# A change to a kernel

A Trainium2 kernel in Tile. Each change is traced through the code before it is run; then its result is given, and at the end why.

## The reference

~~~python
import numpy as np
import jax
import jax.numpy as jnp
def _softmax(x, axis=-1):
    return jax.nn.softmax(x, axis=axis)
def _gelu(x):
    return jax.nn.gelu(x, approximate=True)
def _silu(x):
    return jax.nn.silu(x)
def _sigmoid(x):
    return jax.nn.sigmoid(x)
def _layernorm(x, axis=-1, eps=1e-05):
    m = jnp.mean(x, axis=axis, keepdims=True)
    v = jnp.var(x, axis=axis, keepdims=True)
    return (x - m) / jnp.sqrt(v + eps)
def _scatter_add(tgt, idx, src, axis=0):
    return tgt.at[idx].add(src)
def _segment_sum(src, seg, n):
    return jax.ops.segment_sum(src, seg, n)
kernel_name = 'mk_sandwich_d1_jaxref_r4_75e187'
def setup_inputs(seed: int=0):
    np.random.seed(seed)
    _w = jnp.asarray
    def _L0_attn_setup():
        import jax, jax.numpy as jnp
        import numpy as np
        EMBED = 1024
        HEADS = 16
        HEAD_DIM = EMBED // HEADS
        ROT = 64
        B, S = (1, 512)
        MASK_VAL = -1000000000.0
        def _rotate_every_two(x):
            r = jnp.stack((x[..., 1::2], x[..., ::2]), axis=-1)
            return r.reshape(x.shape)
        def _fixed_pos_embedding(seq_len, rot_dim):
            inv_freq = 1.0 / 10000.0 ** (jnp.arange(0, rot_dim, 2, dtype=jnp.float32) / rot_dim)
            t = jnp.arange(seq_len, dtype=jnp.float32)
            sinusoid = jnp.einsum('i,j->ij', t, inv_freq)
            return (jnp.sin(sinusoid), jnp.cos(sinusoid))
        def _apply_rotary(x, sin, cos):
            sin = jnp.repeat(sin[None, :, None, :], 2, axis=3)
            cos = jnp.repeat(cos[None, :, None, :], 2, axis=3)
            return x * cos + _rotate_every_two(x) * sin
        key = jax.random.key(seed)
        ks = jax.random.split(key, 5)
        sc = 0.02
        return {'hidden_states': jax.random.normal(ks[0], (B, S, EMBED), jnp.float32), 'Wq': jax.random.normal(ks[1], (EMBED, EMBED), jnp.float32) * sc, 'Wk': jax.random.normal(ks[2], (EMBED, EMBED), jnp.float32) * sc, 'Wv': jax.random.normal(ks[3], (EMBED, EMBED), jnp.float32) * sc, 'Wo': jax.random.normal(ks[4], (EMBED, EMBED), jnp.float32) * sc}
    _L0_attn_in = _L0_attn_setup()
    def _L0_ffn_setup():
        import jax, jax.numpy as jnp
        import numpy as np
        LORA_RANK = 16
        LORA_ALPHA = 16
        LORA_SCALE = LORA_ALPHA / LORA_RANK
        key = jax.random.key(seed)
        k1, k2, k3, k4, k5 = jax.random.split(key, 5)
        B, S, D_IN, D_OUT, N_LORA, R = (8, 512, 1024, 1024, 3, LORA_RANK)
        std = 1.0 / np.sqrt(D_IN)
        x = jax.random.normal(k1, (B, S, D_IN), dtype=jnp.float32)
        weight = jax.random.truncated_normal(k2, -3.0, 3.0, (D_OUT, D_IN), dtype=jnp.float32) * std
        bias = jax.random.normal(k3, (D_OUT,), dtype=jnp.float32) * 0.01
        lora_A = jax.random.normal(k4, (N_LORA, R, D_IN), dtype=jnp.float32) * std
        lora_B = jax.random.normal(k5, (N_LORA, D_OUT, R), dtype=jnp.float32) * 0.02
        lora_start_indices = jnp.arange(4, dtype=jnp.int64) * 2
        return {'x': x, 'weight': weight, 'bias': bias, 'lora_A': lora_A, 'lora_B': lora_B, 'lora_start_indices': lora_start_indices}
    _L0_ffn_in = _L0_ffn_setup()
    _d = {'L0_attn_hidden_states': _L0_attn_in['hidden_states'], 'L0_attn_Wq': _L0_attn_in['Wq'], 'L0_attn_Wk': _L0_attn_in['Wk'], 'L0_attn_Wv': _L0_attn_in['Wv'], 'L0_attn_Wo': _L0_attn_in['Wo'], 'L0_ffn_weight': _L0_ffn_in['weight'], 'L0_ffn_bias': _L0_ffn_in['bias'], 'L0_ffn_lora_A': _L0_ffn_in['lora_A'], 'L0_ffn_lora_B': _L0_ffn_in['lora_B'], 'L0_ffn_lora_start_indices': _L0_ffn_in['lora_start_indices']}
    _x0 = _d['L0_attn_hidden_states']
    _d['L0_attn_hidden_states'] = jax.random.normal(jax.random.fold_in(jax.random.key(seed), 1), (8, 512, 1024), dtype=_x0.dtype)
    del _x0
    return _d
def reference(L0_attn_hidden_states, L0_attn_Wq, L0_attn_Wk, L0_attn_Wv, L0_attn_Wo, L0_ffn_weight, L0_ffn_bias, L0_ffn_lora_A, L0_ffn_lora_B, L0_ffn_lora_start_indices):
    def _L0_attn_ref(hidden_states, Wq, Wk, Wv, Wo):
        import jax, jax.numpy as jnp
        import numpy as np
        EMBED = 1024
        HEADS = 16
        HEAD_DIM = EMBED // HEADS
        ROT = 64
        B, S = (1, 512)
        MASK_VAL = -1000000000.0
        def _rotate_every_two(x):
            r = jnp.stack((x[..., 1::2], x[..., ::2]), axis=-1)
            return r.reshape(x.shape)
        def _fixed_pos_embedding(seq_len, rot_dim):
            inv_freq = 1.0 / 10000.0 ** (jnp.arange(0, rot_dim, 2, dtype=jnp.float32) / rot_dim)
            t = jnp.arange(seq_len, dtype=jnp.float32)
            sinusoid = jnp.einsum('i,j->ij', t, inv_freq)
            return (jnp.sin(sinusoid), jnp.cos(sinusoid))
        def _apply_rotary(x, sin, cos):
            sin = jnp.repeat(sin[None, :, None, :], 2, axis=3)
            cos = jnp.repeat(cos[None, :, None, :], 2, axis=3)
            return x * cos + _rotate_every_two(x) * sin
        b, s, e = hidden_states.shape
        q = (hidden_states @ Wq).reshape(b, s, HEADS, HEAD_DIM)
        k = (hidden_states @ Wk).reshape(b, s, HEADS, HEAD_DIM)
        v = (hidden_states @ Wv).reshape(b, s, HEADS, HEAD_DIM)
        sin, cos = _fixed_pos_embedding(s, ROT)
        q = jnp.concatenate([_apply_rotary(q[..., :ROT], sin, cos), q[..., ROT:]], axis=-1)
        k = jnp.concatenate([_apply_rotary(k[..., :ROT], sin, cos), k[..., ROT:]], axis=-1)
        q = q.transpose(0, 2, 1, 3)
        k = k.transpose(0, 2, 1, 3)
        v = v.transpose(0, 2, 1, 3)
        logits = jnp.einsum('bhqd,bhkd->bhqk', q, k)
        causal = jnp.tril(jnp.ones((s, s), dtype=bool))[None, None]
        logits = jnp.where(causal, logits, MASK_VAL)
        logits = logits / jnp.sqrt(jnp.float32(HEAD_DIM))
        attn = jax.nn.softmax(logits, axis=-1)
        out = jnp.einsum('bhqk,bhkd->bhqd', attn, v)
        out = out.transpose(0, 2, 1, 3).reshape(b, s, e)
        return out @ Wo
    def _L0_ffn_ref(x, weight, bias, lora_A, lora_B, lora_start_indices):
        import jax, jax.numpy as jnp
        import numpy as np
        LORA_RANK = 16
        LORA_ALPHA = 16
        LORA_SCALE = LORA_ALPHA / LORA_RANK
        y = jnp.einsum('bsd,od->bso', x, weight) + bias
        B = x.shape[0]
        seg = jnp.searchsorted(lora_start_indices, jnp.arange(B), side='right') - 1
        adapter_idx = jnp.clip(seg - 1, 0, lora_A.shape[0] - 1)
        A = lora_A[adapter_idx]
        Bw = lora_B[adapter_idx]
        lo = jnp.einsum('bsr,bor->bso', jnp.einsum('bsd,brd->bsr', x, A), Bw) * LORA_SCALE
        use_lora = (seg > 0)[:, None, None]
        return y + jnp.where(use_lora, lo, jnp.zeros((), dtype=y.dtype))
    x = L0_attn_hidden_states
    x = x + _layernorm(_L0_attn_ref(_layernorm(x, axis=-1), L0_attn_Wq, L0_attn_Wk, L0_attn_Wv, L0_attn_Wo), axis=-1)
    x = x + _layernorm(_L0_ffn_ref(_layernorm(x, axis=-1), L0_ffn_weight, L0_ffn_bias, L0_ffn_lora_A, L0_ffn_lora_B, L0_ffn_lora_start_indices), axis=-1)
    return x
_drawn_inputs = setup_inputs
def setup_inputs(seed=0):
    import zlib
    import numpy as np
    out = dict(_drawn_inputs(seed))
    spreads = {}
    factors = {'L0_ffn_bias': 8.0}
    for name, (base, spread) in spreads.items():
        noise = np.random.default_rng([zlib.crc32(name.encode()), seed]).standard_normal(out[name].shape)
        drawn = base * np.exp(spread * noise) if base else spread * noise
        out[name] = jnp.asarray(drawn.astype(out[name].dtype))
    for name, factor in factors.items():
        out[name] = (out[name] * factor).astype(out[name].dtype)
    return out
~~~

## The kernel

This version passes the check below. Parts that the changes do not touch are left out, as marked.

~~~python
from collections import defaultdict
from contextlib import ExitStack
import concourse.bass as bass
import concourse.tile as tile
from concourse import mybir
from concourse.bass import ts
from concourse.masks import make_identity
from concourse._compat import with_exitstack
F32 = mybir.dt.float32
I32 = mybir.dt.int32
AF = mybir.ActivationFunctionType
ALU = mybir.AluOpType
PSUM = bass.MemoryType.PSUM
DRAM = bass.MemoryType.DRAM
P = 128
B, S, E = 8, 512, 1024
HEADS, HD = 16, 64
NT = S // P
NK = E // P
NH = NK // 2
HT = S // 2
NG = 2
HALF = 512
NLORA, RANK = 3, 16
NR = NLORA * RANK
EPS = 1e-5
MASK_VAL = -1e9
ALL = slice(None)
PRODUCTS = [
# ... lines 30 to 37 left out
NP = len(PRODUCTS)
GROUPS = {
# ... lines 40 to 47 left out
ORDER = ["P1", "P2", "P4", "P5", "P7", "P6", "P3"]
LAST = ["P1", "P6", "P5", "P7", "P2", "P4", "P3"]
SUB = 256
SUBS = {
# ... lines 52 to 59 left out
SLOTS = ["P6", "P1", "P3", "P5", "P4", "P7", "P2"]
QK = {"P1": "A", "P2": "B", "P6": "D", "P7": "E", "P4": "F", "P5": "D", "P3": "E"}
ACCS = {"a": 1, "b": 2, "c": 2, "d": 1}
SLOT_L = {"L11": 0, "L12": 1, "S3": 2, "L22": 3, "S1": 4, "S2": 5, "S4": 6}
SLOT_R = {"R11": 0, "R21": 1, "T3": 2, "R22": 3, "T1": 4, "T2": 5, "T4": 6}
SUM_R = ((4, 2, 0), (5, 3, 4), (6, 1, 5), (2, 3, 2))
SUM_L = ((4, 2, 3, ALU.add), (5, 4, 0, ALU.subtract), (2, 0, 2, ALU.subtract), (6, 1, 5, ALU.subtract))
LORA = {
    "P2": (0, (0, 1, 6)), "P3": (0, (2, 3, 7)), "P7": (1, (2, 3, 7)), "P4": (1, (4, 5, 8)),
}
LORA_SUB = {"P2": (0, 0), "P3": (0, 1), "P7": (1, 1), "P4": (1, 2)}
class Product:
    def __init__(self, nc, pool, tmp, shape, name, mm, dest):
        self.nc, self.pool, self.tmp, self.shape, self.name = nc, pool, tmp, shape, name
        self.mm, self.dest = mm, dest
        self.acc, self.t = {}, {}
    def product(self, n):
        a = PRODUCTS[n][2]
        first = a not in self.acc
        if first:
            self.acc[a] = self.pool.tile(self.shape, F32, tag="acc", name=f"acc{a}_{self.name}")
        self.mm(self.acc[a], n, first)
    def _tmp(self, n):
        self.t[n] = self.tmp.tile(self.shape, F32, tag=n, name=f"{n}_{self.name}")
        return self.t[n]
# ... lines 85 to 116 left out
):
    nc = tc.nc
    ctx.enter_context(tc.manual_schedule())
    const = ctx.enter_context(tc.tile_pool(name="const", bufs=1))
    dram = ctx.enter_context(tc.tile_pool(name="dram", bufs=1, space=DRAM))
    ident = const.tile([P, P], F32, name="ident")
    make_identity(nc, ident)
    eps = const.tile([P, 1], F32, name="eps")
    nc.gpsimd.memset(eps, EPS)
    eps_sd = const.tile([P, 1], F32, name="eps_sd")
    attn = [dram.tile([P, NG, 2, 7, 2, P], F32, name=f"attn_{b}") for b in range(B)]
    x1d = [dram.tile([P, NT, E], F32, name=f"x1_{b}") for b in range(B)]
    x1t = [dram.tile([P, NT, NK, P], F32, name=f"x1t_{b}") for b in range(B)]
    htd = [dram.tile([P, S], F32, name=f"ht_{b}") for b in range(B)]
    vd = [dram.tile([P, NT, E], F32, name=f"vd_{b}") for b in range(B)]
    xop = [dram.tile([P, 49, 2, 2, P], F32, name=f"xop_{n}") for n in range(B // 2)]
    wop_d = [dram.tile([P, 49, 2, 2, P], F32, name=f"wqk_{g}") for g in range(NG)]
    events = defaultdict(list)
    def run(tick, filler):
# ... lines 136 to 143 left out
        for e in evs:
            if not isinstance(e, tuple):
                e()
            elif e[0] == "post":
                e[1](next(got))
    def at(tick, fn, kind=None):
        events[tick].append((kind, fn) if kind else fn)
    def run_rest():
        for k in sorted(events):
            run(k, None)
        assert not events, sorted(events)
    N2 = len(GROUPS) * NP
    env = {}
    LW = {"wv": {}, "wo": {}, "wf": {}}
    RX = {}
    C = {}
    hts = {}
    role = {n: i for i, n in enumerate(("R11", "R21", "R12", "R22", "T1", "T2", "T4"))}
    def load_left(pool, src, name, n, tag):
        i, j = int(n[1]) - 1, int(n[2]) - 1
        t = LW[name]["S3" if n == "L21" else n] = pool.tile(
            [P, 7, 2, SUB], F32, tag=tag, name=f"{name}_{n}"
        )
        nc.sync.dma_start(out=t[:, 0:4], in_=src[i, j])
    def sub_left(name, n, step, eng):
        t = LW[name][n]
        out, x, y, op = SUM_L[step]
        eng.tensor_tensor(t[:, out], t[:, x], t[:, y], op=op)
    def sum_left(pool, name, n, tag, part, eng):
        W = LW[name]
        x, y, op = {
            "S1": ("S3", "L22", ALU.add), "S3": ("L11", "S3", ALU.subtract),
            "S2": ("S1", "L11", ALU.subtract), "S4": ("L12", "S2", ALU.subtract),
        }[n]
        if n not in W:
            W[n] = pool.tile([P, 7, 2, SUB], F32, tag=tag, name=f"{name}_{n}")
        c = slice(2 * part, min(2 * part + 2, 7))
        eng.tensor_tensor(W[n][:, c], W[x][:, c], W[y][:, c], op=op)
    def open_right(pool, q, n):
        RX[q, n] = pool.tile([P, 7, 2, P], F32, tag=f"g{role[n]}", name=f"{n}_{q}")
    def load_right(pool, q, n):
        g, h = int(n[1]) - 1, int(n[2]) - 1
        open_right(pool, q, n)
        if q < B:
            nc.sync.dma_start(out=RX[q, n], in_=attn[q][:, g, h])
            return
        src = x1t[q - B]
        nc.sync.dma_start(
            out=RX[q, n][:, 0:4].rearrange("p (t k) c n -> p t (k c n)", t=2),
            in_=src[:, 2 * h : 2 * h + 2, ts(g, NH), :].rearrange("p t k n -> p t (k n)"),
        )
    def sub_right(q, n, eng):
        t = RX[q, n]
        for out, x, y in SUM_R:
            eng.tensor_tensor(t[:, out], t[:, x], t[:, y], op=ALU.subtract)
    def sum_right(pool, q, n, eng, part=slice(0, 3)):
        x, y = {"T1": ("R12", "R11"), "T2": ("R22", "T1"), "T4": ("R21", "T2"), "T3": ("R22", "R12")}[n]
        if (q, n) in RX:
            pass
        elif n == "T3":
            RX[q, n] = RX[q, "R12"]
        else:
            open_right(pool, q, n)
        for c in (slice(0, 2), slice(2, 4), slice(4, 7))[part]:
            eng.tensor_tensor(RX[q, n][:, c], RX[q, x][:, c], RX[q, y][:, c], op=ALU.subtract)
    def next_roles():
        old = dict(role)
        for new, was in (("R11", "R11"), ("R21", "R21"), ("R12", "T4"), ("R22", "T1"),
                         ("T1", "R12"), ("T2", "T2"), ("T4", "R22")):
            role[new] = old[was]
    def open_c(q, tag):
        C[q, tag] = env["cp"].tile(
            [P, 2, HALF], F32, tag=tag, bufs=env["cbufs"] if tag[0] == "c" else 1, name=f"{tag}_{q}"
        )
    class Group:
        def __init__(self, q, g):
            self.q, self.name = q, f"{q}_{g}"
            self.L, self.R, self.tag = GROUPS[g]
            self.W = LW["wv" if q < 0 else "wo" if q < B else "wf"]
            self.lora = LORA.get(g) if q >= B else None
            self.acc, self.t, self.opened = {}, {}, False
        def product(self, p):
            l, r, a = SUBS[p]
            first = a not in self.acc
            if first:
                self.acc[a] = env["acc"].tile(
                    [P, SUB], F32, tag=a, bufs=ACCS[a], name=f"acc{a}_{self.name}"
                )
            acc = self.acc[a]
# ... lines 233 to 246 left out
        def dest(self, i, j):
            if not self.opened:
                self.opened = True
                open_c(self.q, self.tag)
            return C[self.q, self.tag][:, j, ts(i, SUB)]
        def drain(self, p):
            acc, t = self.acc, self.t
            add = lambda out, x, a: nc.vector.tensor_tensor(out, acc[a], x, op=ALU.add)
            if p == "P1":
                for n, k in (("p1", 1), ("u2", 2)):
                    t[n] = env["tmp"].tile([P, SUB], F32, tag=n, bufs=k, name=f"{n}_{self.name}")
# ... lines 258 to 267 left out
    def combine(q, out, x, y, eng):
        for j in (ALL,) if eng is nc.vector else (0, 1):
            eng.tensor_tensor(C[q, out][:, j], C[q, x][:, j], C[q, y][:, j], op=ALU.add)
    COMBINE = (
# ... lines 272 to 276 left out
    def products(q0, count, order):
        cur, before, todo = None, None, None
        def fill(q, g, p):
            nonlocal cur, before, todo
            if p == 0:
                before = cur
                cur = Group(q, order(q)[g]) if q < q0 + count else None
            name = SLOTS[p]
            group = before if name == "P3" else cur
            if group:
                group.product(name)
            if todo:
                todo[0].drain(todo[1])
            todo = (group, name) if group else None
        for n in range(count * N2 + 4):
            q, m = divmod(n, N2)
            g, p = divmod(m, NP)
            run(n, lambda q=q, g=g, p=p: fill(q0 + q, g, p))
    ln = {}
    def stats(key, srcs, step):
        small = env["small"]
        if step == 0:
            ln[key] = small.tile([P, 2, 6], F32, tag="bnst", name=f"bn_{key}")
        if step < 2:
            nc.vector.bn_stats(ln[key][:, step, :], srcs[step])
        if step == 1:
            mv = small.tile([P, 2], F32, tag="mv", name=f"mv_{key}")
            nc.vector.bn_aggr(mv, ln[key])
            ln[key] = mv
        if step == 2:
            mv = ln[key]
            sd = small.tile([P, 1], F32, tag="sd", name=f"sd_{key}")
            nc.scalar.activation(sd, mv[:, 1:2], AF.Sqrt, bias=eps, scale=1.0)
            ln[key] = mv, sd
        if step == 3:
            mv, sd = ln[key]
            rs = small.tile([P, 1], F32, tag="rstd", name=f"rstd_{key}")
            nc.vector.reciprocal(rs, sd)
            nb = small.tile([P, 1], F32, tag="nb", name=f"nb_{key}")
            nc.vector.tensor_scalar(nb, mv[:, 0:1], rs, -1.0, op0=ALU.mult, op1=ALU.mult)
            ln[key] = rs, nb
    def norm(key, dst, src):
        rs, nb = ln[key]
        nc.scalar.activation(dst, src, AF.Identity, bias=nb, scale=rs)
    stay, operands, early, psum = ExitStack(), ExitStack(), ExitStack(), ExitStack()
    right = lambda to, name, bufs=1: to.enter_context(
        tc.tile_pool(name=name, bufs=bufs, side="right")
    )
    env.update(
        cbufs=1, small=right(stay, "small0", 4), cp=right(stay, "cp0"), tmp=right(stay, "tmp0")
    )
    gvp, wvp, wvl = (right(operands, name) for name in ("gv", "wv", "wvl"))
    ps_p = env["acc"] = psum.enter_context(tc.tile_pool(name="ps_p0", bufs=1, space=PSUM))
    ps_t = psum.enter_context(tc.tile_pool(name="ps_t0", bufs=2, space=PSUM))
    xp = early.enter_context(tc.tile_pool(name="xp", bufs=4))
    chp = early.enter_context(tc.tile_pool(name="ch0", bufs=1))
    xs = {}
    dve, pool = nc.vector, nc.gpsimd
    def load_x(b, t):
        xs[b, t] = xp.tile([P, E], F32, tag="x", name=f"x_{b}_{t}")
        nc.sync.dma_start(out=xs[b, t], in_=x[b, ts(t, P), :])
    def stats_x(b, t, step):
        stats(f"v{b}_{t}", [xs[b, t][:, ts(h, HALF)] for h in range(2)], step)
    def norm_x(b, t):
        for h in range(2):
            v = xs[b, t][:, ts(h, HALF)]
            norm(f"v{b}_{t}", v, v)
    def transpose_x(b, t, g):
        pt = ps_t.tile([P, NH, P], F32, tag="tp", name=f"ptx_{b}_{t}_{g}")
        for k in range(NH):
            nc.tensor.transpose(pt[:, k, :], xs[b, t][:, ts(NH * g + k, P)], ident)
        return pt
    def keep_x(b, t, g, pt):
        h, c = divmod(t, 2)
        n = f"R{g + 1}{h + 1}"
        if c == 0:
            open_right(gvp, b - B, n)
        nc.scalar.copy(
            RX[b - B, n][:, 2 * c : 2 * c + 2], pt[:, :, :].rearrange("p (k c) n -> p k c n", k=2)
        )
    def store_operand(b, n):
        m = SLOT_R[n]
        nc.sync.dma_start(out=xop[b // 2][:, 7 * m : 7 * m + 7, b % 2], in_=RX[b - B, n])
    def store_v(b, tag, half, h):
        nc.sync.dma_start(out=vd[b][:, 2 * h : 2 * h + 2, ts(half, HALF)], in_=C[b - B, tag])
    def plan_x(b, base):
        at(base + 10, next_roles)
        for t in range(NT):
            at(max(0, base - 12) + t, lambda t=t: load_x(b, t))
            k = (4, 5, 17, 19)[t]
# ... lines 367 to 387 left out
    def prepare(t):
        for m in range(4):
            stats_x(0, t, m)
        norm_x(0, t)
# ... lines 392 to 401 left out
        for t in range(2):
            keep_x(0, t, g, transpose_x(0, t, g))
    for k in range(4):
        sub_left("wv", "L11", k, dve)
    sub_right(-B, "R11", dve)
    at(0, lambda: sub_right(-B, "R21", dve))
    for t in (2, 3):
        at(t - 2, lambda t=t: prepare(t))
    for k in range(4):
        at(2 + k // 2, lambda k=k: sub_left("wv", "L12", k, dve))
    for g in range(2):
        for t in (2, 3):
            at(3 + 2 * g + t - 2, lambda t=t, g=g: transpose_x(0, t, g), "pe")
            at(3 + 2 * g + t - 2, lambda pt, t=t, g=g: keep_x(0, t, g, pt), "post")
    for k, n in ((5, "R12"), (7, "R22")):
        at(k, lambda n=n: sub_right(-B, n, dve))
    for k, n in ((6, "T1"), (8, "T2"), (9, "T4"), (21, "T3")):
        for m in range(3):
            at(k + m // 2, lambda n=n, m=m: sum_right(gvp, -B, n, dve, slice(m, m + 1)))
    for k, n in ((11, "L22"), (13, "S3")):
        for m in range(4):
            at(k + m // 2, lambda n=n, m=m: sub_left("wv", n, m, dve))
    for k, n, eng in ((16, "S1", dve), (24, "S3", dve), (29, "S2", dve), (34, "S4", pool)):
        for m in range(4):
            at(k + m, lambda n=n, m=m, eng=eng: sum_left(wvp, "wv", n, n, m, eng))
    for n, k in (("R11", 1), ("R21", 4), ("R22", 9), ("T1", 12), ("T2", 13), ("T4", 16), ("T3", 30)):
        at(k, lambda n=n: store_operand(0, n))
    for b in range(B):
        base = b * N2
        if b + 1 < B:
            plan_x(b + 1, base)
        for k, *op in COMBINE:
            at(base + k, lambda b=b, op=op: combine(b - B, *op[1:], op[0]))
        for k, tag, half, h in ((22, "c11", 0, 0), (53, "c21", 1, 0), (54, "c12", 1, 1), (57, "c22", 0, 1)):
            at(base + k, lambda b=b, tag=tag, half=half, h=h: store_v(b, tag, half, h))
    def plan_wqk(chunks, pool, g, n, ticks):
        k, w, half = n // 4, n // 2 % 2, n % 2
        def load():
            t = chunks[g, n] = pool.tile([P, 7, 7, 64], F32, tag="chunk", name=f"wc_{g}_{n}")
            nc.sync.dma_start(out=t[:, 0:4, 0:4], in_=wqk[g, k, w, half])
        def sums(m):
            t = chunks[g, n]
            out, x, y, op = SUM_L[m % 4]
            if m < 4:
                out, x, y = (t[:, i, 0:4] for i in (out, x, y))
            else:
                out, x, y = (t[:, :, i] for i in (out, x, y))
            nc.gpsimd.tensor_tensor(out, x, y, op=op)
        def store():
            nc.sync.dma_start(
                out=wop_d[g][:, :, k, w, ts(half, 64)],
                in_=chunks[g, n][:, :, :, :].rearrange("p r s n -> p (r s) n"),
            )
        at(ticks[0], load)
        for m in range(8):
            at(ticks[1] + m * ticks[2], lambda m=m: sums(m))
        at(ticks[3], store)
    chunks = {}
    for n in range(8):
        base = (n + 1) * N2 if n < 7 else (B - 1) * N2 + 22
        plan_wqk(chunks, chp, 0, n, (base, base + 4, 1, base + 16))
    at((B - 1) * N2 + 40, lambda: start_ring())
    UQ = NG * B // 2
    PAIRS = B
    phase_a, streams, work2 = ExitStack(), ExitStack(), {}
    def start_ring():
        early.close()
        work2["ring"] = streams.enter_context(tc.tile_pool(name="ring", bufs=9))
        for n in range(8):
            load_slot(n)
    slots = {}
    def load_slot(n):
        if n >= UQ * N2:
            return
        u, m = divmod(n, N2)
        g, bp = divmod(u, B // 2)
        l, r, _ = GROUPS[list(QK)[m // NP]]
        sl, sr, _ = PRODUCTS[m % NP]
        slots[n] = []
        for tag, src, i in (
            ("ls", wop_d[g], 7 * SLOT_L[l] + SLOT_L[sl]), ("xs", xop[bp], 7 * SLOT_R[r] + SLOT_R[sr])
        ):
            t = work2["ring"].tile([P, 2, 2, P], F32, tag=tag, name=f"{tag}_{n}")
            nc.sync.dma_start(out=t, in_=src[:, i])
            slots[n].append(t)
    CU = {}
    def open_cu(u, tag):
        CU[u, tag] = cq.tile([P, 2, 2, 2, 2, P], F32, tag=tag, name=f"{tag}_q{u}")
    def quad_group(u, m):
        n0 = u * N2 + m * NP
        def mm(acc, p, first):
            ls, xs_ = slots.pop(n0 + p)
            for w in range(2):
                for k in range(2):
                    nc.tensor.matmul(
                        acc[:, :, w, :], lhsT=ls[:, k, w, :], rhs=xs_[:, :, k, :],
                        start=(first and w == 0 and k == 0), stop=True, skip_group_check=True,
                    )
        name = list(QK)[m]
        opened = []
        def dest(i, j):
            if not opened:
                opened.append(1)
                open_cu(u, QK[name])
            return CU[u, QK[name]][:, i, j]
        return Product(nc, ps_p, pw, [P, 2, 2, P], f"q{u}_{name}", mm, dest)
    def add_cu(u, out, x, i, eng):
        o, x = CU[u, out][:, i], CU[u, x][:, i]
        eng.tensor_tensor(o, o, x, op=ALU.add)
    qk = {}
    def rotate(u, j, q, step, m={}):
        e, o = (CU[u, n][:, q] for n in (("B", "F"), ("E", "D"))[j])
        ev, ov = (v.rearrange("p j s w n -> p j (s w) n") for v in (e, o))
        tab = [
            v[:, j * HT : (j + 1) * HT].rearrange("p (j n) -> p j n", j=2).unsqueeze(2)
            .broadcast_to([P, 2, 4, P]) for v in (cos, sin)
        ]
        if step == 0:
            for i in range(2):
                m[i] = pw.tile([P, 2, 4, P], F32, tag=f"m{i}", name=f"m{i}_{u}_{j}_{q}")
            nc.vector.tensor_tensor(m[0], ov, tab[1], op=ALU.mult)
            nc.vector.tensor_tensor(m[1], ev, tab[1], op=ALU.mult)
        elif step == 1:
            nc.vector.tensor_tensor(ev, ev, tab[0], op=ALU.mult)
            nc.vector.tensor_tensor(ov, ov, tab[0], op=ALU.mult)
        elif step == 2:
            nc.gpsimd.tensor_tensor(ev, ev, m[0], op=ALU.add)
            nc.gpsimd.tensor_tensor(ov, ov, m[1], op=ALU.add)
        else:
            for s in range(2):
                for h in range(4):
                    i = 2 * q + h // 2
                    if (u, i, s) not in qk:
                        qk[u, i, s] = work2["qk"].tile([P, NT, 2, P], F32, tag="qk", name=f"qk_{u}_{i}_{s}")
                    for c, v in ((0, e), (1, o)):
                        r = (h % 2) * HD + c * 32
                        nc.sync.dma_start(
                            out=qk[u, i, s][r : r + 32, 2 * j : 2 * j + 2],
                            in_=v[h * 32 : (h + 1) * 32, :, s],
                        )
    def plan_unit(u, base):
        dve, pool = nc.vector, nc.gpsimd
        for k, eng, out, x in (
            (15, pool, "B", "A"), (22, pool, "A", "D"), (29, pool, "E", "A"), (36, pool, "F", "E"),
            (43, dve, "A", "D"), (44, dve, "D", "E"), (50, dve, "E", "A"),
        ):
            for i in range(2):
                at(base + k, lambda out=out, x=x, i=i, eng=eng: add_cu(u, out, x, i, eng))
        for j, q, ticks in (
            (0, 0, (39, 40, 41, 43)), (0, 1, (46, 47, 48, 50)),
        ) + (
            ((1, 0, (51, 52, 53, 55)), (1, 1, (54, 55, 56, 58)))
            if u + 1 < UQ else ((1, 0, (50,) * 4), (1, 1, (51,) * 4))
        ):
            for step in range(4):
                at(base + ticks[step], lambda j=j, q=q, step=step: rotate(u, j, q, step))
    ops = {}
    class Pair:
        def __init__(self, u, n):
            self.u = u
            self.s, self.i = divmod(n, NH)
            self.g, bp = divmod(u, B // 2)
            self.b = 2 * bp + self.s
            self.name = f"{u}_{n}"
            self.pr, self.sm, self.ps = {}, {}, {}
        def load(self):
            self.v = work2["v"].tile([P, NT, P], F32, tag="v", name=f"v_{self.name}")
            nc.sync.dma_start(out=self.v, in_=vd[self.b][:, :, ts(NH * self.g + self.i, P)])
        def scores(self, qbs):
            qT, kT = (qk[self.u, self.i, self.s][:, :, w] for w in range(2))
            ps = ps_s.tile([P, 2, S], F32, tag="s", name=f"s_{self.name}_{qbs[0]}")
            at = 0
            for qb in qbs:
                L = (qb + 1) * P
                for j in range(2):
                    r = slice(j * HD, (j + 1) * HD)
                    nc.tensor.matmul(
                        ps[:, j, at : at + L],
                        lhsT=qT[r, qb],
                        rhs=kT[r, : qb + 1],
                        start=True,
                        stop=True,
                    )
                self.ps[qb] = ps[:, :, at : at + L]
                at += L
        def exps(self, qbs):
            pr = work2["work"].tile([P, 2, S], F32, tag="pr", bufs=3, name=f"pr_{self.name}_{qbs[0]}")
            at = 0
            for qb in qbs:
                L = (qb + 1) * P
                v = self.pr[qb] = pr[:, :, at : at + L]
                at += L
                nm = work2["small"].tile([P, 2], F32, tag="nm", name=f"nm_{self.name}_{qb}")
                sm = self.sm[qb] = work2["small"].tile([P, 2], F32, tag="sm", name=f"sm_{self.name}_{qb}")
                for j in range(2):
                    nc.vector.tensor_tensor_reduce(
                        out=v[:, j, :],
                        in0=self.ps[qb][:, j, :],
                        in1=work2["mask"][:, S - L :],
                        scale=-1.0 / HD**0.5,
                        scalar=3.0e38,
                        op0=ALU.add,
                        op1=ALU.min,
                        accum_out=nm[:, j : j + 1],
                    )
                    nc.scalar.activation(
                        v[:, j, :], v[:, j, :], AF.Exp,
                        bias=nm[:, j : j + 1], scale=-1.0, accum_out=sm[:, j : j + 1],
                    )
        def scale(self, qbs):
            for qb in qbs:
                rs = work2["small"].tile([P, 2], F32, tag="rs", name=f"rs_{self.name}_{qb}")
                nc.vector.reciprocal(rs, self.sm[qb])
                for j in range(2):
                    v = self.pr[qb][:, j, :]
                    nc.scalar.mul(v, v, rs[:, j : j + 1])
        def transpose(self, qbs):
            if qbs[0] == 0:
                self.pT = [
                    work2["work"].tile([P, NT, S], F32, tag="pT", name=f"pT_{self.name}_{j}")
                    for j in range(2)
                ]
            self.pt = []
            for j in range(2):
                pt = ps_t.tile([P, NT, P], F32, tag="tp", name=f"ptp_{self.name}_{qbs[0]}_{j}")
                n = 0
                for qb in qbs:
                    for kb in range(qb + 1):
# ... lines 630 to 632 left out
        def keep(self, qbs):
            for j in range(2):
                copy = nc.scalar.copy if j == 0 else nc.vector.tensor_copy
                if qbs[0] == 0:
                    copy(self.pT[j][:, 0, 0 : 2 * P], self.pt[j][:, 0:2, :])
                    copy(self.pT[j][:, 1, P : 2 * P], self.pt[j][:, 2, :])
                else:
                    (qb,) = qbs
                    copy(self.pT[j][:, : qb + 1, ts(qb, P)], self.pt[j][:, : qb + 1, :])
        def values(self):
            self.po = po = ps_v.tile([P, S], F32, tag="v", name=f"po_{self.name}")
            for kb in range(NT):
                for j in range(2):
                    nc.tensor.matmul(
                        po[j * HD : (j + 1) * HD, kb * P :],
                        lhsT=self.v[:, kb, ts(j, HD)],
                        rhs=self.pT[j][:, kb, kb * P :],
                        start=(kb == 0),
                        stop=(kb == NT - 1),
                    )
        def store(self):
            key = self.b, self.g
            if key not in ops:
                ops[key] = work2["ops"].tile([P, 2, 7, 2, P], F32, tag="ops", name=f"ops_{self.b}_{self.g}")
            kq, i = divmod(self.i, 2)
            nc.vector.tensor_copy(
                ops[key][:, :, kq : kq + 3 : 2, i, :],
                self.po[:, :].rearrange("p (h t n) -> p h t n", h=2, t=2),
            )
        def sum(self, step):
            t = ops[self.b, self.g]
            if step < 4:
                out, x, y = SUM_R[step]
                nc.gpsimd.tensor_tensor(t[:, :, out], t[:, :, x], t[:, :, y], op=ALU.subtract)
            else:
                nc.sync.dma_start(out=attn[self.b][:, self.g], in_=t)
        def plan(self, base):
            A, B2, C3 = (0, 1), (2,), (3,)
            at(base, lambda: self.scores(A), "pe")
            at(base, lambda _: self.exps(A), "post")
            at(base + 2, lambda: self.scores(B2), "pe")
            at(base + 2, lambda _: self.exps(B2), "post")
            at(base + 2, self.load)
            at(base + 4, lambda: self.scores(C3), "pe")
            at(base + 4, lambda _: self.exps(C3), "post")
            for k, qbs in ((6, A), (8, B2), (10, C3)):
                at(base + k - 2, lambda qbs=qbs: self.scale(qbs))
                at(base + k, lambda qbs=qbs: self.transpose(qbs), "pe")
                at(base + k, lambda _, qbs=qbs: self.keep(qbs), "post")
            at(base + 12, self.values, "pe")
            at(base + 12, lambda _: self.store(), "post")
            if self.i == NH - 1:
                for m, k in enumerate((14, 15, 16, 17, 19)):
                    at(base + k, lambda m=m: self.sum(m))
    products(-B, B, lambda q: ORDER)
    psum.close()
    operands.close()
    late = {k - (B * N2 + 4): events[k] for k in sorted(events)}
    events.clear()
    events.update(late)
    cq, pw, trig, chp = (
        streams.enter_context(tc.tile_pool(name=name, bufs=1)) for name in ("cq", "pw", "trig", "ch")
    )
    ps_p = phase_a.enter_context(tc.tile_pool(name="ps_p", bufs=3, space=PSUM))
    ps_s = phase_a.enter_context(tc.tile_pool(name="ps_s", bufs=1, space=PSUM))
    ps_t = phase_a.enter_context(tc.tile_pool(name="ps_t", bufs=2, space=PSUM))
    ps_v = phase_a.enter_context(tc.tile_pool(name="ps_v", bufs=1, space=PSUM))
    cos = trig.tile([P, S], F32, name="cos")
    sin = trig.tile([P, S], F32, name="sin")
    idx_sb = const.tile([P, B + 2], F32, name="idx_sb")
    sel = const.tile([P, B], F32, name="sel")
    def start_attention():
        stay.close()
        for name, bufs in (("small", 4), ("ops", 2), ("qk", 10), ("v", 3), ("work", 2), ("ac", 1)):
            work2[name] = right(phase_a, name, bufs)
        ac = work2["ac"]
        mask = work2["mask"] = ac.tile([P, S], F32, name="mask")
        nc.sync.dma_start(out=cos, in_=rope[0])
        nc.sync.dma_start(out=sin, in_=rope[1])
        nc.gpsimd.memset(mask, 0.0)
        nc.gpsimd.affine_select(
            out=mask[:, S - P :], in_=mask[:, S - P :], compare_op=ALU.is_ge, fill=MASK_VAL,
            base=0, pattern=[[-1, P]], channel_multiplier=1,
        )
        select_adapters(ac)
    def select_adapters(ac):
        nc.sync.dma_start(out=idx_sb, in_=lora_idx)
        st_i = ac.tile([P, 4], I32, name="st_i")
        nc.sync.dma_start(out=st_i, in_=starts.to_broadcast([P, 4]))
        st_f = ac.tile([P, 4], F32, name="st_f")
        nc.vector.tensor_copy(st_f, st_i)
        le = ac.tile([P, 4, B], F32, name="le")
        for n in range(4):
            nc.vector.tensor_scalar(
                le[:, n, :], idx_sb[:, 2:], st_f[:, n : n + 1], None, op0=ALU.is_ge
            )
        low = ac.tile([P, B], F32, name="low")
        nc.vector.tensor_scalar(low, le[:, 0, :], -1.0, 2.0, op0=ALU.mult, op1=ALU.add)
        nc.vector.tensor_tensor(low, low, le[:, 1, :], op=ALU.mult)
        nc.vector.tensor_tensor(low, low, le[:, 0, :], op=ALU.add)
        nc.vector.tensor_scalar(sel, le[:, 3, :], 3.0, None, op0=ALU.add)
        nc.vector.tensor_tensor(sel, sel, low, op=ALU.subtract)
        nc.vector.tensor_tensor(sel, sel, le[:, 2, :], op=ALU.mult)
        nc.vector.tensor_tensor(sel, sel, low, op=ALU.add)
        nc.vector.tensor_scalar(sel, sel, idx_sb[:, 0:1], None, op0=ALU.is_equal)
    at(10, start_attention)
    for n in range(8):
        base = 20 + n * 18
        plan_wqk(chunks, chp, 1, n, (base, base + 3, 1, base + 12))
    cur, before = None, None
    def unit_product(n):
        nonlocal cur, before
        u, m = divmod(n, N2)
        m, p = divmod(m, NP)
        if p == 0:
            before, cur = cur, quad_group(u, m)
        cur.product(p)
        if p:
            cur.drain(p)
        elif before:
            before.drain(NP)
        load_slot(n + 8)
    for u in range(UQ + 1):
        base = u * N2
        if u < UQ:
            plan_unit(u, base)
        if u:
            for n in range(PAIRS):
                Pair(u - 1, n).plan(base + 10 + (n * N2 + PAIRS // 2) // PAIRS)
        if u < UQ:
            for n in range(base, base + N2):
                run(n, lambda n=n: unit_product(n))
        else:
            run(base, lambda: cur.drain(NP))
            for k in range(base + 1, base + 4):
                run(k, None)
            streams.close()
            wop = tc.alloc_tile_pool(name="w2", bufs=1)
            gp = tc.alloc_tile_pool(name="g2", bufs=1)
            eng = nc.gpsimd
            load_left(wop, wo, "wo", "L11", "L11")
            load_right(gp, 0, "R11")
            load_left(wop, wo, "wo", "L12", "L12")
            load_right(gp, 0, "R21")
            load_right(gp, 0, "R12")
            load_right(gp, 0, "R22")
            load_left(wop, wo, "wo", "L22", "L22")
            load_left(wop, wo, "wo", "L21", "S3")
            for n in ("L11", "L12", "T1", "T2", "T4", "L22", "S3"):
                if n[0] == "T":
                    sum_right(gp, 0, n, eng)
                else:
                    for k in range(4):
                        sub_left("wo", n, k, eng)
            run_rest()
    phase_a.close()
    with ExitStack() as a:
        wop2 = a.enter_context(tc.tile_pool(name="w2b", bufs=1, side="right"))
        cp = a.enter_context(tc.tile_pool(name="cp", bufs=1, side="right"))
        lc = a.enter_context(tc.tile_pool(name="lc", bufs=1, side="right"))
        rows = a.enter_context(tc.tile_pool(name="rows", bufs=3, side="right"))
        small = a.enter_context(tc.tile_pool(name="small2", bufs=3, side="right"))
        tmp = a.enter_context(tc.tile_pool(name="tmp2", bufs=1, side="right"))
        ps_p = a.enter_context(tc.tile_pool(name="ps_p2", bufs=1, space=PSUM))
        ps_t = a.enter_context(tc.tile_pool(name="ps_t2", bufs=2, space=PSUM))
        env.update(acc=ps_p, cp=cp, tmp=tmp, small=small, cbufs=2)
        la_sb = lc.tile([P, NK, HD], F32, name="la_sb")
        nc.gpsimd.memset(la_sb, 0.0)
        nc.sync.dma_start(out=la_sb[:, :, 0:NR], in_=lora_a.rearrange("(k p) r -> p k r", p=P))
        lb_sb = lc.tile([P, E], F32, name="lb_sb")
        nc.gpsimd.memset(lb_sb, 0.0)
        env["lb"] = lb_sb
        nc.sync.dma_start(out=lb_sb[0:NR, :], in_=lora_b)
        nc.sync.dma_start(out=lb_sb[HD : HD + NR, :], in_=lora_b)
        nc.sync.dma_start(out=lb_sb[NR : NR + 1, :], in_=bias)
        NQ = 2 * B
        hto = {}
        def load_ht(b):
            t = hts[b] = lc.tile([P, 9, P], F32, tag="htb", name=f"htb_{b}")
            nc.sync.dma_start(out=t[:, 0:4], in_=htd[b][:, :].rearrange("p (t n) -> p t n", t=NT))
        def sub_ht(b):
            t = hts[b]
            nc.gpsimd.tensor_tensor(t[:, 4:6], t[:, 0:2], t[:, 2:4], op=ALU.subtract)
            nc.gpsimd.tensor_tensor(t[:, 6:9], t[:, 0:6:2], t[:, 1:6:2], op=ALU.subtract)
        def halves(q, t):
            h, j = divmod(t, 2)
            tags = (("c11", "c21"), ("c12", "c22") if q + 1 == NQ else ("c22", "c12"))[h]
            return [C[q, tag][:, j, :] for tag in tags]
        row = {}
        def load_row(q, t):
            row[q, t] = rows.tile([P, E], F32, tag="row", name=f"row_{q}_{t}")
            src = x[q, ts(t, P), :] if q < B else x1d[q - B][:, t, :]
            nc.sync.dma_start(out=row[q, t], in_=src)
        def add_row(q, t, h):
            c = halves(q, t)[h]
            nc.gpsimd.tensor_tensor(c, c, row[q, t][:, ts(h, HALF)], op=ALU.add)
        def store_rows(q, t):
            for h, c in enumerate(halves(q, t)):
                dst = x1d[q][:, t, ts(h, HALF)] if q < B else out[q - B, ts(t, P), ts(h, HALF)]
                nc.sync.dma_start(out=dst, in_=c)
        xT = {}
        def transpose_x1(q, t, g):
            if (q, t // 2) not in xT:
                xT[q, t // 2] = cp.tile([P, 2, NK, P], F32, tag="xT", name=f"xT_{q}_{t // 2}")
            pt = ps_t.tile([P, NH, P], F32, tag="tp", name=f"ptf_{q}_{t}_{g}")
            for k in range(NH):
                nc.tensor.transpose(pt[:, k, :], row[q, t][:, ts(NH * g + k, P)], ident)
            return pt
        def keep_x1(q, t, g, pt):
            nc.scalar.copy(xT[q, t // 2][:, t % 2, ts(g, NH), :], pt)
        def lora_in(q, h):
            ph = ps_t.tile([P, NH, P], F32, tag="tp", name=f"ph_{q}_{h}")
            for k in range(NK):
                r = (k % 2) * HD
                nc.tensor.matmul(
                    ph[r : r + HD, 0:2, :], lhsT=la_sb[:, k, :], rhs=xT[q, h][:, :, k, :],
                    start=(k < 2), stop=(k >= NK - 2),
                )
            return ph
        def lora_keep(q, h, ph):
            ht = hto[q, h] = lc.tile([P, 2 * P], F32, tag="ht", name=f"ht_{q}_{h}")
            nc.vector.tensor_scalar(
                ht, ph[:, 0:2, :], sel[:, q : q + 1], idx_sb[:, 1:2], op0=ALU.mult, op1=ALU.add
            )
        def store_x1(q, h):
            nc.sync.dma_start(out=htd[q][:, h * 2 * P : (h + 1) * 2 * P], in_=hto[q, h])
            nc.sync.dma_start(out=x1t[q][:, 2 * h : 2 * h + 2], in_=xT[q, h])
        def plan_right(q, base):
            at(base + 6, next_roles)
# ... lines 862 to 896 left out
        def plan_rows(q, base):
            for t in range(NT):
                k = base + 55 + 7 * t
                key = f"{'o' if q < B else 'y'}{q}_{t}"
# ... lines 901 to 922 left out
        def plan_last(q, base):
            def ready(t, h):
                key = f"y{q}_{t}"
                if key not in ln:
                    ln[key] = small.tile([P, 2, 6], F32, tag="bnst", name=f"bn_{key}")
                nc.vector.bn_stats(ln[key][:, h, :], halves(q, t)[h])
            def moments_of(t):
                key = f"y{q}_{t}"
                mv = small.tile([P, 2], F32, tag="mv", name=f"mv_{key}")
                nc.vector.bn_aggr(mv, ln[key])
                sd = small.tile([P, 1], F32, tag="sd", name=f"sd_{key}")
                nc.scalar.activation(sd, mv[:, 1:2], AF.Sqrt, bias=eps, scale=1.0)
                ln[key] = mv, sd
            def end(t, h, eng):
                key = f"y{q}_{t}"
                c = halves(q, t)[h]
                norm(key, c, c)
                eng.tensor_tensor(c, c, row[q, t][:, ts(h, HALF)], op=ALU.add)
                nc.sync.dma_start(out=out[q - B, ts(t, P), ts(h, HALF)], in_=c)
            def sum_c12(j):
                nc.vector.tensor_tensor(
                    C[q, "c12"][:, j, :], C[q, "A"][:, j, :], C[q, "U"][:, j, :], op=ALU.add
                )
# ... lines 946 to 963 left out
        for q in range(NQ):
            base = q * N2
            if q + 1 < NQ:
                plan_right(q + 1, base)
# ... lines 968 to 992 left out
_OUTS = [((B, S, E), "float32")]
def _shape_constants():
    import numpy as np
    inv_freq = np.float32(1.0) / np.power(
        np.float32(10000.0), np.arange(0, HD, 2, dtype=np.float32) / np.float32(HD)
    )
    ang = np.arange(S, dtype=np.float32)[:, None] * inv_freq[None, :]
    rope = np.stack([np.tile(np.cos(ang).T, (4, 1)), np.tile(np.sin(ang).T, (4, 1))])
    idx = np.zeros((P, B + 2), np.float32)
    idx[:, 0] = -1
    for r in (0, HD):
        idx[r : r + NR, 0] = np.arange(NR) // RANK + 2
    idx[NR, 1] = 1
# ... lines 1006 to 1018 left out
):
# ... lines 1020 to 1022 left out
    def by_octets(w):
        w = np.asarray(w).reshape(2, 2, 2, P, NG, 2, 4, HD // 2, 2)
        w = w.transpose(4, 2, 3, 8, 0, 5, 1, 6, 7).reshape(NG, 2, P, 4, 4, 2, 64)
        return w.transpose(0, 1, 5, 2, 3, 4, 6)
    def by_quarters(w):
        w = np.asarray(w).reshape(2, 2, 2, P, 2, 2, SUB)
        return w.transpose(4, 0, 3, 5, 1, 2, 6).reshape(2, 2, P, 4, 2, SUB)
# ... lines 1030 to 1045 left out
    for name, a in given.items():
        a = np.ascontiguousarray(a)
        arrays[f"in_{name}_dram"] = a
        args.append(
            nc.dram_tensor(
# ... lines 1051 to 1053 left out
    for i, (shape, dtype) in enumerate(_OUTS):
        args.append(
            nc.dram_tensor(
# ... lines 1057 to 1064 left out
~~~

## The check

Each version is built for the chip and then run in the instruction-level simulator with its race detector on. The run must end, and the outputs must be finite and agree with the reference within bounds. A version can fail by a data race, a semaphore race, a deadlock, NaN or inf, wrong values, a read of memory that it has not written, or a refusal by the build. The simulator fills memory that was never written with NaN and refuses most reads of bytes that still belong to an earlier tile. Tile gives a tile its slot at its first write; tiles of one tag take their slots in the order in which the code first writes them, while other ready work may be reordered; a deadlock over slots is found when the kernel is built.

## Change 1, to the kernel above

~~~diff
--- before.py
+++ after.py
@@ -457,10 +457,10 @@
             at(ticks[1] + m * ticks[2], lambda m=m: sums(m))
         at(ticks[3], store)
     chunks = {}
-    for n in range(8):
-        base = (n + 1) * N2 if n < 7 else (B - 1) * N2 + 22
+    for n, b in enumerate((1, 2, 3, 3, 4, 5, 6, 7)):
+        base = b * N2 + (22 if n == 3 else 0)
         plan_wqk(chunks, chp, 0, n, (base, base + 4, 1, base + 16))
-    at((B - 1) * N2 + 40, lambda: start_ring())
+    at((B - 1) * N2 + 34, lambda: start_ring())
     UQ = NG * B // 2
     PAIRS = B
     phase_a, streams, work2 = ExitStack(), ExitStack(), {}
@@ -528,17 +528,15 @@
             nc.gpsimd.tensor_tensor(ev, ev, m[0], op=ALU.add)
             nc.gpsimd.tensor_tensor(ov, ov, m[1], op=ALU.add)
         else:
-            for s in range(2):
-                for h in range(4):
-                    i = 2 * q + h // 2
-                    if (u, i, s) not in qk:
-                        qk[u, i, s] = work2["qk"].tile([P, NT, 2, P], F32, tag="qk", name=f"qk_{u}_{i}_{s}")
-                    for c, v in ((0, e), (1, o)):
-                        r = (h % 2) * HD + c * 32
-                        nc.sync.dma_start(
-                            out=qk[u, i, s][r : r + 32, 2 * j : 2 * j + 2],
-                            in_=v[h * 32 : (h + 1) * 32, :, s],
-                        )
+            for h in range(4):
+                i = 2 * q + h // 2
+                if (u, i) not in qk:
+                    qk[u, i] = work2["qk"].tile([P, NT, 2, 2, P], F32, tag="qk", name=f"qk_{u}_{i}")
+                for c, v in ((0, e), (1, o)):
+                    r = (h % 2) * HD + c * 32
+                    nc.sync.dma_start(
+                        out=qk[u, i][r : r + 32, 2 * j : 2 * j + 2], in_=v[h * 32 : (h + 1) * 32]
+                    )
     def plan_unit(u, base):
         dve, pool = nc.vector, nc.gpsimd
         for k, eng, out, x in (
@@ -559,7 +557,7 @@
     class Pair:
         def __init__(self, u, n):
             self.u = u
-            self.s, self.i = divmod(n, NH)
+            self.i, self.s = divmod(n, 2)
             self.g, bp = divmod(u, B // 2)
             self.b = 2 * bp + self.s
             self.name = f"{u}_{n}"
@@ -568,7 +566,7 @@
             self.v = work2["v"].tile([P, NT, P], F32, tag="v", name=f"v_{self.name}")
             nc.sync.dma_start(out=self.v, in_=vd[self.b][:, :, ts(NH * self.g + self.i, P)])
         def scores(self, qbs):
-            qT, kT = (qk[self.u, self.i, self.s][:, :, w] for w in range(2))
+            qT, kT = (qk[self.u, self.i][:, :, self.s, w] for w in range(2))
             ps = ps_s.tile([P, 2, S], F32, tag="s", name=f"s_{self.name}_{qbs[0]}")
             at = 0
             for qb in qbs:
@@ -703,7 +701,7 @@
     sel = const.tile([P, B], F32, name="sel")
     def start_attention():
         stay.close()
-        for name, bufs in (("small", 4), ("ops", 2), ("qk", 10), ("v", 3), ("work", 2), ("ac", 1)):
+        for name, bufs in (("small", 4), ("ops", 2), ("qk", 5), ("v", 3), ("work", 2), ("ac", 1)):
             work2[name] = right(phase_a, name, bufs)
         ac = work2["ac"]
         mask = work2["mask"] = ac.tile([P, S], F32, name="mask")
@@ -737,8 +735,8 @@
         nc.vector.tensor_scalar(sel, sel, idx_sb[:, 0:1], None, op0=ALU.is_equal)
     at(10, start_attention)
     for n in range(8):
-        base = 20 + n * 18
-        plan_wqk(chunks, chp, 1, n, (base, base + 3, 1, base + 12))
+        base = n // 2 * N2 + (8, 27)[n % 2]
+        plan_wqk(chunks, chp, 1, n, (base, base + 4, 1, base + 14))
     cur, before = None, None
     def unit_product(n):
         nonlocal cur, before
~~~

### Trace

1. Hunks in order.
 - `for n, b in enumerate((1, 2, 3, 3, 4, 5, 6, 7))`: new ticks for the eight group 0 chunks (pool `ch0`, tag `chunk`, one slot; DRAM `wop_d[0]`). `start_ring` moves from offset 40 to 34.
 - `rotate`: `qk[u, i, s]` of [P,4,2,P] becomes `qk[u, i]` of [P,4,2,2,P], with one DMA for both s.
 - `Pair.__init__`: `self.i, self.s = divmod(n, 2)`. This touches tags `v` and `ops`.
 - `scores`: reads `qk[...][:, :, self.s, w]`.
 - Pool `qk`: bufs 10 to 5.
 - Group 1 chunks: `base = n // 2 * N2 + (8, 27)[n % 2]`, store at base+14 (pool `ch`, DRAM `wop_d[1]`).

2. Constants. `xop` and `wop_d` have 49 operand slots and `load_slot` splits with `divmod(n, N2)` and `m // NP`. Seven groups in `QK` and seven entries in `SLOT_L` give NP = 7 and N2 = 49.

3. Group 0 chunk ticks. The bases are 49, 98, 147, 169, 196, 245, 294, 343, with stores at base+16: 65, 114, 163, 185, 212, 261, 310, 359. With one slot, each load must follow the previous store. The tightest cases are 163 before 169 and 185 before 196. Sums run at base+4 to base+11, before the store. These are ordered.

4. Does `start_ring` at 343+34 = 377 close `early` too soon? Chunk 7 stores at 359. The last x tiles come from `plan_x(7, 294)`: loads at 282 to 285 and printed processing offsets up to 19. Part of `plan_x` is left out, but batch 7 products start at 343 and need those operands. The ring's first eight slots read `wop_d[0]`, complete at 359, and `xop[0]`, from batches 0 and 1. The set of open pools is the same as at the old tick 383, so no space is added. Nothing printed fails here.

5. Shapes in `rotate`. `e` is `CU[u, n][:, q]`, shape [P,2,2,2,P] with axes j, s, w, n (the `rearrange("p j s w n -> ...")` names them). `v[h*32:(h+1)*32]` is [32,2,2,2,128]; `qk[u, i][r:r+32, 2*j:2*j+2]` is [32,2,2,2,128] with the same axis order. For h = 3, c = 1: r = 64+32 = 96, ending at 128. Partitions are in dim 0 on both sides, as the Trainium skill's SBUF page asks.

6. Operands in `scores`. `qk[...][:, :, s, w]` is [P,4,P]; `lhsT=qT[r, qb]` is [64,128] and `rhs=kT[r, :qb+1]` is [64, qb+1, 128] with step 512 elements. The output is at most 512 columns. Both operands start at the same partition, 0 or 64. Legal, and the s selected is the s of `self.b`.

7. Space of `qk`: 10 × 4 KiB = 40 KiB before, 5 × 8 KiB = 40 KiB after. Unchanged.

8. Can five `qk` slots deadlock? Tiles i = 0, 1 of a unit are first written at 43, and i = 2, 3 at 50 (q = 1). In unit u+1, relative to its base, the readers of u's tiles are pairs n at 10 + (49n+4)//8: 10, 16, 22, 28, 34, 41, 47, 53, with last scores 4 later.
 - At 43: u+1's i=0 takes the spare slot; i=1 needs u's i=0, last read by pair 1 at 20.
 - At 50: i=2 needs u's i=1, last read by pair 3 at 32; i=3 needs u's i=2, last read by pair 5 at 45.
 - u's i=3 is read by pairs 6 and 7 up to 57 and holds the fifth slot. The next demand is at 92.
 Each release precedes the demand in code order. j = 1 at 55 and 58 writes into tiles already open. The final unit uses 50 and 51 for j=1; its q=1, j=0 also runs at 50 and claims the same tile keys. Five slots suffice.

9. `ops`, two slots. Both s of a unit are now open together: s=0 first written at 22, s=1 at 28. Pair 6 sums at 61 to 64 and stores at 66; the next unit's s=0 first writes at 71. Pair 7 sums at 67 to 70 and stores at 72; the next s=1 writes at 77. Stores of i=3 at 59 and 65 precede the sums at 61 and 67. The gaps are narrow but the order holds. `v` keeps one load per pair in the same sequence of ticks.

10. Group 1 chunk ticks: n=0 at 8, store 22; n=1 at 27, store 41; n=2 at 57, store 71; n=3 at 76, store 90; n=4 at 106, store 120; n=5 at 125, store 139; n=6 at 155, store 169; n=7 at 174, sums 178 to 185, store 188. The single chunk slot is free before each load. Tick 8 comes before `start_attention` at 10, but `chp` is the `ch` pool opened before that, so this is harmless.

11. When is `wop_d[1]` first read? `unit_product(n)` ends with `load_slot(n + 8)`. In `load_slot`, `u, m = divmod(n, N2)` and `g, bp = divmod(u, B // 2)`; g = 1 first at u = 4, n = 196. That load is issued by `unit_product(188)`, in `run(188, ...)`. The last store is also at tick 188. The old schedule stored at 20+126+12 = 158, thirty ticks ahead.

12. Which goes first inside tick 188? The body of `run` is partly left out, but its printed tail is the loop that begins `for e in evs: if not isinstance(e, tuple): e()`, followed directly by `def at`. The store event is a plain callable, so it runs in that last loop. The loop does not call `filler`, and nothing follows it, so `filler` is called in the earlier lines. Thus `load_slot(196)` is written before chunk 7's `store()`.

13. Do the bytes overlap? Chunk 7 has k = 7//4 = 1, w = 3 % 2 = 1, half = 1, and writes `wop_d[1][:, :, 1, 1, 64:128]` in all 49 slots. `load_slot(196)` reads `src[:, i]`, the whole [P,2,2,P] of one slot, with that quarter included. The only writer of those bytes is this store. The dependency recorded is the store after the read, so there is no race: the read gets bytes never written on every schedule. `load_slot(197)` at tick 189 is after the store and sound.

14. Effect: `ls_196` has 64 unwritten columns at k=1, w=1, which the simulator fills with NaN. The first matmul group of unit 4 would consume them.

15. Weighing. The `qk` regrouping, slot counts and pair reordering all close. The one fault is the tick-188 coincidence, certain given the tail of `run`. The expected failure is a read of never-written DRAM in `wop_d[1]` by the load of slot 196; NaN on the way is the next most likely report of the same fault.

Verdict before the run: it reads memory that it has not written, or goes out of bounds (chance of passing: 10 in 100).

### Result

The version produced NaN or inf.

~~~text
NonfiniteError: wqk_1_115 has 8192 nan elements, 12.5%
~~~

## Trying a fix

Steps 11 to 13 found this fault. The message names `wqk_1`, the name of `wop_d[1]`: 8192 is 128 × 64, one 64-column quarter, and 12.5% of a [P, 2, 2, P] slot's 65536. The last chunk's store must be issued before tick 188.

~~~diff
--- before.py
+++ after.py
@@ -737,5 +737,5 @@
     for n in range(8):
         base = n // 2 * N2 + (8, 27)[n % 2]
-        plan_wqk(chunks, chp, 1, n, (base, base + 4, 1, base + 14))
+        plan_wqk(chunks, chp, 1, n, (base, base + 4, 1, base + 12))
     cur, before = None, None
     def unit_product(n):
~~~

The last store moves from 188 to 186, after its sums end at 185 and before `load_slot(196)` at 188, so that load waits for written bytes. Every other chunk still stores after its last sum and frees the single slot before the next load. No space is added. The remaining risk is a fault that the NaN hid in the regrouped `qk` or `ops` tiles; their counts close in the trace. Chance of passing: 92 in 100.

The patched version passed the check.

The run confirms that the order of the last store and the load of slot 196 was the fault. The patched version, not run on a chip, cures it: that store moves from 188 to 186. It gives up two of the three ticks between each chunk's last sum and its store. The try's "one 64-column quarter" is false: 64 of 512 columns are an eighth. No run tested the `qk` hunks alone.

## Why change 1 failed

The rule comes from the code and the stated check: dependencies follow the order in which accesses are written, so a store written later cannot feed the read, and unwritten memory holds NaN. The passing kernel stored n=7 at 146+12 = 158, thirty ticks before the read. A chip would be harmed too (not run): the load would take whatever those DRAM bytes held as weights for k.

The trace in hindsight. The cause was reached, but the failure was ranked as a never-written read, with NaN only second. Steps 11 to 13 decided it.

Step 8 is false: "10, 16, 22, 28, 34". Pair 4 starts at 10 + 200//8 = 35; the slot argument is unaffected. Step 13 is false: "with that quarter included". The bytes are an eighth of the slot. Step 15 is false: "NaN on the way is the next most likely report". NaN was the report.

Step 12 rested on the left-out lines of `run`, inferring the filler's place from the printed tail; the message bears out that order. Step 4 left part of `plan_x` open, and the patched version, which keeps that hunk, passes.

To carry over. When the schedule of writes to a DRAM operand is retimed, compare the tick of the last store to the bytes with the tick at which the prefetch, here eight slots ahead, first reads those bytes. If the ticks are equal, find which of the two is written first within the tick.
